# A change to a kernel

A Trainium2 kernel in Tile. Each change is traced through the code before it is run; then its result is given, and at the end why.

## The inputs

From the reference program:

~~~python
kernel_name = 'mk_conv_preact_d2_conv_nchw512_769f76'
~~~

The reference program's inputs, by name, type and shape:

~~~text
x: float32 [2, 512, 64, 64]
L0_conv_dw_w: float32 [512, 1, 3, 3]
L0_conv_dw_b: float32 [512]
L0_conv_ln_g: float32 [512]
L0_conv_ln_b: float32 [512]
L0_conv_off_w: float32 [512, 288]
L0_conv_off_b: float32 [288]
L0_conv_mask_w: float32 [512, 144]
L0_conv_mask_b: float32 [144]
L0_conv_in_w: float32 [512, 512]
L0_conv_in_b: float32 [512]
L0_conv_out_w: float32 [512, 512]
L0_conv_out_b: float32 [512]
L1_conv_Wq: float32 [64, 512]
L1_conv_Wk: float32 [64, 512]
L1_conv_Wv: float32 [512, 512]
L1_conv_align_w: float32 [64]
L1_conv_Wfc: float32 [512, 512]
L1_conv_bfc: float32 [512]
L1_conv_gamma: float32 [512]
L1_conv_beta: float32 [512]
~~~

## The kernel

This version passes the check below. Parts that the changes do not touch are left out, as marked.

~~~python
from collections import deque
from contextlib import ExitStack
from itertools import zip_longest
import concourse.bass as bass
import concourse.tile as tile
from concourse import mybir
from concourse.masks import make_identity
from concourse._compat import with_exitstack
F32 = mybir.dt.float32
I32 = mybir.dt.int32
AF = mybir.ActivationFunctionType
ALU = mybir.AluOpType
AX = mybir.AxisListType
PSUM = bass.MemoryType.PSUM
DRAM = bass.MemoryType.DRAM
P = 128
NB = 2
C = 512
KB = C // P
H = W = 64
S = H * W
# ... lines 22 to 24 left out
G = 16
# ... lines 26 to 29 left out
NCH = S // CH
ROWS = CH // W
# ... lines 32 to 35 left out
DQ = 64
# ... lines 37 to 39 left out
def general_path(ctx: ExitStack, tc: tile.TileContext, t_in: dict, out: bass.AP):
# ... lines 41 to 44 left out
    dram = ctx.enter_context(tc.tile_pool(name="dram", bufs=1, space=DRAM))
# ... lines 46 to 52 left out
    def load_w(name, cols, pool):
# ... lines 54 to 78 left out
    with ExitStack() as l0:
        wp = l0.enter_context(tc.tile_pool(name="l0w", bufs=1))
        big = l0.enter_context(tc.tile_pool(name="l0big", bufs=4))
        cv = l0.enter_context(tc.tile_pool(name="l0conv", bufs=2))
        gp = l0.enter_context(tc.tile_pool(name="l0gather", bufs=4))
        sm = l0.enter_context(tc.tile_pool(name="l0small", bufs=2))
# ... lines 85 to 105 left out
        ones = wp.tile([P, P], F32, name="ones_c")
        nc.vector.memset(ones, 1.0 / C)
        def build_table(n):
            for kb in range(KB):
                raw = []
# ... lines 111 to 237 left out
        def step(queue):
            while queue:
                try:
                    next(queue[0])
                    return
                except StopIteration:
                    queue.popleft()
# ... lines 245 to 305 left out
    with ExitStack() as l1:
        xc = l1.enter_context(tc.tile_pool(name="xc", bufs=10))
        bnp = l1.enter_context(tc.tile_pool(name="bnp", bufs=1))
        gamma = load("L1_conv_gamma", [P, KB], None, bnp)
        beta = load("L1_conv_beta", [P, KB], None, bnp)
        bst = bnp.tile([P, KB, NB * NCH, 6], F32, name="bst")
        last = []
        with ExitStack() as at:
            aw = at.enter_context(tc.tile_pool(name="l1w", bufs=1))
            kv = at.enter_context(tc.tile_pool(name="l1kv", bufs=1))
            wk2 = at.enter_context(tc.tile_pool(name="l1work", bufs=2))
            ps = at.enter_context(tc.tile_pool(name="l1ps", bufs=2, space=PSUM))
            wq = load_w("wqT", DQ, aw)
            wk = load_w("wkT", DQ, aw)
            wfc = load_w("wfcT", C, aw)
            al = load("L1_conv_align_w", [DQ, 1], None, aw)
            bfc = load("L1_conv_bfc", [P, KB], None, aw)
            ones = aw.tile([P, P], F32, name="ones_k")
            nc.vector.memset(ones, 1.0)
            nmz = aw.tile([P, 4, DQ + 1], F32, name="nmz")
            nc.vector.memset(nmz, 0.0)
            wv = xc.tile([P, KB, C], F32, tag="xc", name="wv")
            nc.sync.dma_start(wv, t_in["L1_conv_Wv"].rearrange("(kb p) m -> p kb m", p=P))
            wc = aw.tile([P, KB, C], F32, name="wc")
            for cb in range(KB):
                pw = ps.tile([P, C], F32, tag="mm", name="pw")
                for kb in range(KB):
                    nc.tensor.matmul(
                        pw, wv[:, kb, cb * P : (cb + 1) * P], wfc[:, kb, :],
                        start=(kb == 0), stop=(kb == KB - 1),
                    )
                nc.scalar.copy(wc[:, cb, :], pw)
            for n in range(NB):
# ... lines 339 to 346 left out
                for ch in range(NCH):
# ... lines 348 to 354 left out
                    xs.append(xt)
                    pk = ps.tile([P, CH], F32, tag="mm", name="pk")
                    for kb in range(KB):
                        nc.tensor.matmul(
                            pk[:DQ, :], wk[:, kb, :], xt[:, kb, :], start=(kb == 0), stop=(kb == KB - 1)
                        )
                    nc.scalar.activation(kT[:DQ, ch * CH : (ch + 1) * CH], pk[:DQ, :], AF.Tanh)
                    for sub in range(4):
                        pv = ps.tile([P, C], F32, tag="av", bufs=4, name="pv")
                        for kb in range(KB):
                            nc.tensor.matmul(
                                pv, xt[:, kb, sub * P : (sub + 1) * P], wc[:, kb, :],
# ... lines 367 to 369 left out
                def queries(qb):
# ... lines 371 to 378 left out
                    mx = wk2.tile([P, 4, NCH], F32, name="mx")
                    for qi in range(4):
                        for j in range(NCH):
# ... lines 382 to 391 left out
                    nc.scalar.copy(q[DQ : DQ + 1, :], pn[DQ : DQ + 1, :])
                    return q
                q = queries(0)
                for qb in range(NCH):
                    qn = queries(qb + 1) if qb + 1 < NCH else None
                    av = [ps.tile([P, CH], F32, tag="av", bufs=4, name=f"av{cb}") for cb in range(KB)]
                    tot = wk2.tile([P, CH], F32, name="tot", bufs=1)
                    def probs(kt):
# ... lines 400 to 403 left out
                        if kt == 0:
                            nc.vector.tensor_copy(tot, e)
                        else:
                            nc.vector.tensor_add(tot, tot, e)
# ... lines 408 to 418 left out
                    nc.tensor.matmul(pr, ones, tot, start=True, stop=True)
# ... lines 420 to 422 left out
                    for cb in range(KB):
# ... lines 424 to 430 left out
                        nc.vector.scalar_tensor_tensor(
                            ct[:, cb, :], pf, bfc[:, cb : cb + 1], ct[:, cb, :], ALU.add, ALU.add
                        )
                        nc.vector.bn_stats(bst[:, cb, n * NCH + qb, :], ct[:, cb, :])
                    if n + 1 < NB:
                        nc.sync.dma_start(c0_d[qb], ct)
                    else:
                        last.append(ct)
                    q = qn
        fin = l1.enter_context(tc.tile_pool(name="fin", bufs=4))
# ... lines 441 to 450 left out
        for n in reversed(range(NB)):
            for ch in range(NCH):
                xr = fin.tile([P, KB, CH], F32, name="xr")
                nc.sync.dma_start(xr, x1_d[n][ch])
                if n + 1 < NB:
                    ct = fin.tile([P, KB, CH], F32, name="cr")
                    nc.scalar.dma_start(ct, c0_d[ch])
                else:
                    ct = last[ch]
# ... lines 460 to 467 left out
PR, PC = 4, 8
# ... lines 469 to 472 left out
NW = 25
NSEQ = NB * NCH
SUM_MAX = 1e20
NG = S // P // 4
SLOTS = 7 * (NG + 1)
LEAD = 4
SCORE_MAX = 6.0
@with_exitstack
def kernel_body(ctx: ExitStack, tc: tile.TileContext, t_in: dict, out: bass.AP):
    nc = tc.nc
    keep = ctx.enter_context(tc.tile_pool(name="keep", bufs=1))
    far = keep.tile([P, NSEQ], F32, name="far")
    sums = keep.tile([P, 2, 4 * G], F32, name="sums")
    nc.vector.memset(sums, 0.0)
    al = keep.tile([DQ, 2], F32, name="al_f")
    nc.gpsimd.dma_start(al[:, 0:1], t_in["L1_conv_align_w"])
    nc.vector.tensor_reduce(al[:, 1:2], al[:, 0:1], AX.X, ALU.max, apply_absolute_value=True)
    nc.vector.memset(al[:, 0:1], 1.0 / SCORE_MAX)
    window_path(tc, t_in, out, far, sums)
    with tc.tile_pool(name="flag", bufs=1) as fp, tc.tile_pool(name="flagps", bufs=1, space=PSUM) as fps:
# ... lines 493 to 498 left out
        nc.vector.tensor_reduce(sm1, sums, AX.XY, ALU.max)
# ... lines 500 to 512 left out
    with tc.If(again > 0):
        general_path(tc, t_in, out)
@with_exitstack
def window_path(ctx: ExitStack, tc: tile.TileContext, t_in: dict, out: bass.AP, far: bass.AP, sums: bass.AP):
    nc = tc.nc
    x_v = t_in["x"].rearrange("n (cb p) h w -> n p cb (h w)", p=P)
    out_v = out.rearrange("n (cb p) h w -> n p cb (h w)", p=P)
    const = ctx.enter_context(tc.tile_pool(name="wconst", bufs=1))
    dram = ctx.enter_context(tc.tile_pool(name="wdram", bufs=1, space=DRAM))
    x1_d = [dram.tile([NCH, P, KB, CH], F32, name=f"wx1_{n}") for n in range(NB)]
# ... lines 523 to 530 stand in the diff
        return t
    def load_w(name, cols, pool, **kw):
        return load(name, [P, KB, cols], t_in[name].rearrange("(kb p) m -> p kb m", p=P), pool, **kw)
    gmat = load("gmat", [P, P])
    ident = const.tile([P, P], F32, name="ident")
    make_identity(nc, ident)
    eps = const.tile([P, 1], F32, name="eps")
    nc.vector.memset(eps, EPS)
    stats2 = [const.tile([P, KB, NCH, 6], F32, name=f"stats2_{n}") for n in range(NB)]
# ... lines 540 to 565 left out
    def group_norm(mv, k, small, psum):
        result = []
        for _ in group_norm_steps(mv, k, small, psum, result):
            pass
        return result
    with ExitStack() as l0:
        wp = l0.enter_context(tc.tile_pool(name="w0w", bufs=1))
        io = l0.enter_context(tc.tile_pool(name="w0io", bufs=1))
        cv = l0.enter_context(tc.tile_pool(name="w0conv", bufs=1))
        sm = l0.enter_context(tc.tile_pool(name="w0small", bufs=1))
        ps = l0.enter_context(tc.tile_pool(name="w0ps", bufs=4, space=PSUM))
        xt_d = [dram.tile([WIN, WIN, C], F32, name=f"xt_{n}") for n in range(NB)]
# ... lines 578 to 589 left out
        nc.sync.dma_start(in_w, t_in["L0_conv_in_w"].rearrange("(kb p) m -> p kb m", p=P))
        in_b = load("L0_conv_in_b", [P, KB], t_in["L0_conv_in_b"].rearrange("(kb p) -> p kb", p=P), wp)
# ... lines 592 to 598 left out
        nc.sync.dma_start(om_w0, t_in["om_w"].rearrange("(kb p) m -> p kb m", p=P))
        om_b0 = cv.tile([P, 3 * GP], F32, tag="dT", name="om_b_sb", bufs=2)
        nc.sync.dma_start(om_b0, t_in["om_b"].partition_broadcast(P))
# ... lines 602 to 604 left out
        out_w = load_w("L0_conv_out_w", C, wp)
        out_b = load("L0_conv_out_b", [P, KB], None, wp)
        wv = cv.tile([P, KB, C], F32, tag="dT", name="wv", bufs=2)
        nc.sync.dma_start(wv, t_in["L1_conv_Wv"].rearrange("(kb p) m -> p kb m", p=P))
        wf = [io.tile([P, C], F32, tag="res", name="wf", bufs=4) for _ in range(KB)]
        for kb in range(KB):
            nc.sync.dma_start(wf[kb], t_in["wfcT"][kb * P : (kb + 1) * P, :])
        ones = wp.tile([P, P], F32, name="ones_c")
        nc.vector.memset(ones, 1.0 / C)
# ... lines 614 to 623 left out
        edge = io.tile([P, ROWS + 2, W], F32, name="raw", bufs=3).rearrange("p r c -> p (r c)")[:, :C]
        nc.sync.dma_start(edge, t_in["L0_conv_in_b"].partition_broadcast(P))
        nc.vector.tensor_scalar(edge, edge, -1.0, None, ALU.mult)
        def border():
            for n in range(NB):
# ... lines 629 to 632 left out
        def image_stats(n):
            mv = sm.tile([P, KB, 2], F32, name="gn_mv")
            room = [early[:, 0], early[:, 1], io.tile([P, CH], F32, name="xraw")] if n else []
            pieces, ahead = deque((kb, h) for kb in range(KB) for h in range(NCH)), deque()
            def refill():
                while len(ahead) < 3 and pieces:
                    k2, h2 = pieces.popleft()
                    ahead.append(room[len(pieces) % 3])
# ... lines 641 to 644 left out
            for kb in range(KB):
                st = sm.tile([P, NCH, 6], F32, name="gn_st")
                for h in range(NCH):
                    if n == 0:
                        t = img[kb][:, h * CH : (h + 1) * CH]
                    else:
                        refill()
                        t = ahead.popleft()
# ... lines 653 to 662 left out
        def project(i):
            n, ch = divmod(i, NCH)
# ... lines 665 to 667 left out
            raws = deque()
            def read(kb):
                if i < 3:
                    raws.append(img[kb][:, lo * W : hi * W].rearrange("p (r c) -> p r c", c=W))
                else:
                    t = io.tile([P, ROWS + 2, W], F32, name="raw", bufs=3)
                    nc.sync.dma_start(t[:, : hi - lo, :].rearrange("p r c -> p (r c)"), x_v[n, :, kb, lo * W : hi * W])
                    raws.append(t[:, : hi - lo, :])
# ... lines 676 to 680 left out
            if ch == NCH - 1:
                nc.gpsimd.memset(xn[:, :, ROWS + 1, :], 0.0)
            for kb in range(KB):
                nc.scalar.activation(
                    xn[:, kb, r0 : r0 + hi - lo, :], raws.popleft(),
# ... lines 686 to 690 left out
            for t in range(ROWS // 2):
# ... lines 692 to 699 left out
                nc.scalar.copy(xj, pq)
# ... lines 701 to 704 left out
        def features(i):
# ... lines 706 to 716 left out
            for kb in range(KB):
                for tap in (0, 2, 3, 4, 5, 6, 7, 8):
                    dst, src, wt = tap_of(kb, tap)
                    nc.vector.scalar_tensor_tensor(dst, src, wt, dst, ALU.mult, ALU.add)
                    if tap < 8:
                        yield
                if kb == 1:
                    if i == 1:
                        tot = io.tile([P, ROWS + 2, W], F32, name="raw", bufs=3).rearrange("p r c -> p (r c)")[:, :CH]
                    else:
                        tot = sm.tile([P, CH], F32, tag="tot", name="tot")
                    nc.gpsimd.tensor_add(tot, a[:, 0, :], a[:, 1, :])
                elif kb > 1:
                    nc.gpsimd.tensor_add(tot, tot, a[:, kb, :])
                yield
            def mean_over_c(tot):
                p = ps.tile([P, CH], F32, tag="mm", name="p_mean")
                nc.tensor.matmul(p, ones, tot, start=True, stop=True)
                return p
            mu = mean_over_c(tot)
            yield
            nc.vector.tensor_sub(a, a, mu.unsqueeze(1).to_broadcast([P, KB, CH]))
            f = cv.tile([P, KB, CH], F32, tag="feat", name="feat")
            for kb in range(KB):
                nc.scalar.activation(f[:, kb, :], a[:, kb, :], AF.Square)
                if kb == 1:
                    sq = sm.tile([P, CH], F32, tag="tot", name="sq")
# ... lines 744 to 748 left out
            rstd = sm.tile([P, CH], F32, tag="tot", name="rstd")
# ... lines 750 to 762 left out
        def weights(i):
# ... lines 764 to 817 left out
            at = sm.tile([P, G, 4, 32], F32, tag="tx", name="at")
# ... lines 819 to 829 left out
        def fetch(i, s):
            if i >= NSEQ:
                return
            n, ch = divmod(i, NCH)
            t = io.tile([P, PX, C], F32, name="patch", bufs=2)
            for p in range(PX):
                nc.sync.dma_start(
                    t[:SN, p, :], xt_d[n][ch * ROWS + PR * s : ch * ROWS + PR * s + SY, PC * p : PC * p + SX, :]
                )
            patches[i, s] = t
        def sample(i):
            n, ch = divmod(i, NCH)
            at = [awT[32 * t : 32 * t + NW].rearrange("w g (c s r p) -> w c r g s p", c=2, s=2, r=PR) for t in range(4)]
            for d0 in range(0, PR * PC, 4):
# ... lines 844 to 850 left out
                copy = nc.vector.tensor_copy if i == NSEQ - 1 and d0 % PC else nc.scalar.copy
# ... lines 852 to 858 left out
            for s in range(2):
                xp = patches.pop((i, s))
                for cb in range(KB):
# ... lines 862 to 867 left out
                    for q in range(4):
# ... lines 869 to 872 left out
                        copy = nc.vector.tensor_copy if i == NSEQ - 1 and q % 2 else nc.scalar.copy
# ... lines 874 to 904 left out
        def period(y, v, m, w, f, g, p, more, last):
# ... lines 906 to 942 left out
            for k, steps in enumerate((1, 2, 2, 2)):
                p()
                w(steps)
                if k == 0:
                    if last:
# ... lines 948 to 952 left out
                if k < 3 and (k or not last):
# ... lines 954 to 959 left out
        def next_to_last(y, v, m, w):
# ... lines 961 to 967 left out
            for _ in range(4):
# ... lines 969 to 977 left out
        def last_period(y, v, m, _):
# ... lines 979 to 981 left out
            for steps in (2, 2, 2, 1):
                m(2)
                y(steps)
                next(norm, None)
            for _ in range(8):
                m()
                next(norm, None)
            for _ in norm:
                pass
        def value_weights():
            for cb in range(KB):
                pw = ps.tile([P, C], F32, tag="mm", name="pw")
                for kb in range(KB):
                    nc.tensor.matmul(
                        pw, wv[:, kb, cb * P : (cb + 1) * P], wf[kb], start=(kb == 0), stop=(kb == KB - 1)
                    )
                t = io.tile([P, C], F32, tag="xj", name="wc_part", bufs=2)
                nc.scalar.copy(t, pw)
# ... lines 1000 to 1012 left out
        later, y, f = image_stats(1), Chain(sample, NSEQ), Chain(features, 2)
        def more():
            next(later, None)
        with tc.manual_schedule():
            p0, p1, p2 = [Chain(project, i) for i in range(3)]
            f0, f1, v, products = Chain(features, 0), Chain(features, 1), Chain(weights, 0), value_weights()
# ... lines 1019 to 1029 left out
            next(products)
            p1()
            f1(2)
            next(products)
# ... lines 1034 to 1046 left out
            next(products)
# ... lines 1048 to 1054 left out
            fetch(0, 0)
            fetch(0, 1)
# ... lines 1057 to 1072 left out
            next(products)
            run(output_bias())
            v()
            for i in range(NSEQ):
                if i == NCH - 3:
                    run(later)
                    for k, name in enumerate(("wkT", "wqT", "wkT")):
                        nc.sync.dma_start(wkq[:, :, k, :], t_in[name].rearrange("(kb p) m -> p kb m", p=P))
                    for h in range(2):
                        nc.sync.dma_start(al[h * DQ : (h + 1) * DQ, :], t_in["L1_conv_align_w"])
                w, m, g = Chain(weights, i + 1), Chain(sample, i), Chain(features, i + 3)
# ... lines 1084 to 1090 left out
    with ExitStack() as l1, tc.manual_schedule():
        HC = C // 2
        HQ = CH // 2
        ring = l1.enter_context(tc.tile_pool(name="w1ring", bufs=38, reuse_waits="tile"))
        bnp = l1.enter_context(tc.tile_pool(name="w1bnp", bufs=1))
        bst = bnp.tile([P, KB, NB * NCH, 6], F32, name="bst")
# ... lines 1097 to 1099 left out
        def piece(name, shape=(P, 2, CH)):
            return ring.tile(list(shape), F32, tag="r", name=name)
        kept = {}
        waiting = deque((n, qb, h) for n in reversed(range(NB)) for qb in range(NCH) for h in range(2))
        ready = deque()
        def fetch(new):
            n, qb, h = waiting.popleft()
            xr = new("xr")
            nc.sync.dma_start(xr, x1_d[n][qb][:, 2 * h : 2 * h + 2, :])
            ct = None
            if n + 1 < NB or qb < NCH - 2:
                ct = new("cr")
                nc.sync.dma_start(ct, c_d[n][qb][:, 2 * h : 2 * h + 2, :])
            ready.append((n, qb, h, ct, xr))
        with ExitStack() as inner:
            wk = inner.enter_context(tc.tile_pool(name="w1work", bufs=1))
            ps = inner.enter_context(tc.tile_pool(name="w1ps", bufs=1, space=PSUM))
            def bank(name):
                return ps.tile([P, 4, HQ], F32, tag="A", name=name, bufs=3)
# ... lines 1119 to 1121 left out
                def tile(self, shape, dtype, tag, name):
                    return pair_bank(name)[:, 0, :]
            ones = bnp.tile([P, P], F32, name="ones_k")
            nc.vector.memset(ones, 1.0)
            def normalize(t, k0, sc, bi):
                for r in range(2):
                    k = k0 + r
                    nc.scalar.activation(
                        t[:, r, :], t[:, r, :], AF.Identity, bias=bi[:, k : k + 1], scale=sc[:, k : k + 1]
                    )
            def load_chunk(n, ch, queue, name="xt"):
                halves = [piece(name) for _ in range(2)]
# ... lines 1134 to 1136 left out
            def load_pixels(n, i, queue):
                return [load_chunk(n, 2 * i + h, queue) for h in range(2)]
            def sum_pixels(engine, pair):
                (a_lo, a_hi), (b_lo, b_hi) = pair
                s = [piece("xs") for _ in range(4)]
                engine.tensor_add(s[0], b_lo, b_hi)
                engine.tensor_sub(s[1], s[0], a_lo)
                engine.tensor_sub(s[2], a_lo, b_lo)
                engine.tensor_sub(s[3], a_hi, s[1])
                return s
            def value_output():
                t = [piece("wc") for _ in range(2)]
# ... lines 1149 to 1151 left out
            def sum_value_output(wc):
                b = [x.rearrange("p r (l c) -> p l r c", l=2) for x in wc]
                t = [piece("wcs", (P, 2, 2, HC)) for _ in range(2)]
                nc.vector.tensor_sub(t[0][:, 0], b[0][:, 1], b[0][:, 0])
                nc.vector.tensor_sub(t[0][:, 1], b[1][:, 1], t[0][:, 0])
# ... lines 1157 to 1191 stand in the diff
                for h in range(2):
                    nc.sync.dma_start(q[h * DQ : (h + 1) * DQ], q_d[n][k])
                return q
            class Chunk:
                def __init__(self, n, k):
                    self.n, self.k = n, k
# ... lines 1198 to 1203 stand in the diff
            def transform(t):
                x = blocks(t)
                nc.vector.tensor_sub(x[:, 1], x[:, 1], x[:, 0])
            def produce(c, key, g):
                h, qh = ROW[key]
                i, u = divmod(g, 2)
                p = pair_bank("pS")
                for a in range(2):
                    r = slice(a * DQ, (a + 1) * DQ)
                    nc.tensor.matmul(
                        p[:, a, :], keys[r, i, (2 * u + h) * P : (2 * u + h + 1) * P], c.q[r, qh, :], start=True, stop=True
                    )
                e = piece("e")
# ... lines 1217 to 1227 stand in the diff
                nc.vector.tensor_add(t1, t1, c.e["e3", g])
                if g < NG:
                    add_total(c, 1, t1)
            def settle(c, key, g):
                e = c.e[key, g]
                transform(e)
                if key in ("e0", "e2"):
                    add_total(c, 0, e)
# ... lines 1236 to 1247 stand in the diff
                for h in range(2):
                    c.e[f"e{2 * h + qh}", NG] = x[h]
            def norm_residual(c, qh):
                for h in range(2):
                    normalize(c.e[f"e{2 * h + qh}", NG], 2 * h, *norms[c.n])
            def scale_residual(c, qh):
                for h in range(2):
                    t = c.e[f"e{2 * h + qh}", NG]
                    nc.vector.tensor_mul(t, t, rin[:, qh, :].unsqueeze(1).to_broadcast([P, 2, CH]))
                    transform(t)
                if qh:
                    second_row(c, NG)
            def inner_sums(c, p, g):
                x = blocks(c.e[ORDER[p][0], g])
                t = wk.tile([P, 3, HQ], F32, name="tt", bufs=LEAD + 1)
                nc.vector.tensor_sub(t[:, 0], x[:, 1], x[:, 3])
# ... lines 1264 to 1270 stand in the diff
            def products(c, p, g, v, t):
                if g == 0:
                    c.acc = bank("accx"), bank("accy")
                ax, ay = c.acc
                x = blocks(c.e[ORDER[p][0], g])
                for out, blk, op, first, final in (
# ... lines 1277 to 1280 left out
                ):
                    nc.tensor.matmul(out, v[:, blk, :], op, start=(first and g == 0), stop=(final and g == NG))
            def first_copy(c):
                ax, ay = c.acc
                u = wk.tile([P, HQ], F32, name="u")
                nc.scalar.copy(u, ax[:, 0])
                return u
            def finish(c, t, ch, qh):
                nc.vector.tensor_mul(t, t, rin[:, qh, :].unsqueeze(1).to_broadcast([P, 2, CH]))
                for r in range(2):
                    cb = 2 * ch + r
                    nc.scalar.activation(t[:, r, :], t[:, r, :], AF.Identity, bias=bfc[:, cb : cb + 1])
                yield
                qb = 2 * c.k + qh
                for r in range(2):
                    nc.vector.bn_stats(bst[:, 2 * ch + r, c.n * NCH + qb, :], t[:, r, :])
                yield
                if c.n + 1 == NB and c.k + 1 == NCH // 2:
                    kept[qb, ch] = t
                else:
                    nc.sync.dma_start(c_d[c.n][qb][:, 2 * ch : 2 * ch + 2, :], t)
            def collect(c, p, u, acc):
                ax, ay = acc
                t = piece("ct")
                y = blocks(t)
                bc = [P, 2, HQ]
                nc.vector.tensor_add(y[:, 0:2], u.unsqueeze(1).to_broadcast(bc), ax[:, 1:3])
                nc.vector.tensor_add(y[:, 2:4], y[:, 1].unsqueeze(1).to_broadcast(bc), ay[:, 0:2])
                nc.vector.tensor_add(y[:, 1], y[:, 3], ay[:, 2])
                nc.vector.tensor_sub(y[:, 2:4], y[:, 2:4], ay[:, 3].unsqueeze(1).to_broadcast(bc))
# ... lines 1311 to 1314 left out
                elif p == 1:
                    nc.vector.tensor_add(t, t, m["all"])
                    yield
                    yield from finish(c, t, 0, 0)
                elif p == 2:
                    nc.vector.tensor_add(t, t, m["all"])
                    m["low"] = t
                elif p == 3:
                    nc.vector.tensor_add(t, t, m.pop("all"))
                    m["high"] = t
                elif p == 4:
                    nc.vector.tensor_add(m["low"], m["low"], t)
                    nc.vector.tensor_add(m["high"], m["high"], t)
                elif p == 5:
                    high = m.pop("high")
                    nc.vector.tensor_add(high, high, t)
                    nc.vector.tensor_add(t, t, m["low"])
                    yield
                    for _ in zip_longest(finish(c, high, 0, 1), finish(c, t, 1, 1)):
                        yield
                else:
                    nc.vector.tensor_add(t, t, m.pop("low"))
                    yield
                    yield from finish(c, t, 1, 0)
            EVENTS = {}
            for g, l in enumerate((9, 10, 12, 13, 14, 16, 17, 18)):
                EVENTS.setdefault(g - 18, []).append(("e0", g))
                EVENTS.setdefault(g - 9, []).append(("e2", g))
                EVENTS.setdefault(g, []).append(("e3", g))
                EVENTS.setdefault(l, []).append(("e1", g))
            class Attention:
                def __init__(self, n):
                    self.n = n
                    self.chunks = [Chunk(n, k) for k in range(NCH // 2)]
                    self.v, self.t, self.open, self.ends = {}, {}, [], []
                def before(self, l, c):
                    for done in self.open:
                        settle(*done)
                    self.open = []
                    for key, g in EVENTS.get(l, ()):
                        produce(c, key, g)
                        self.open.append((c, key, g))
                def sums(self, s):
                    if s < NCH // 2 * SLOTS:
                        k, l = divmod(s, SLOTS)
                        self.t[s] = inner_sums(self.chunks[k], *divmod(l, NG + 1))
                def fetch(self, s):
                    if s < NCH // 2 * SLOTS:
                        self.v[s] = load_values(self.n, *divmod(s % SLOTS, NG + 1))
                def at(self, l, c, s):
                    if l in (-7, 8):
                        load_residual(c, int(l > 0))
                    if l in (-3, 11):
                        norm_residual(c, int(l > 0))
                    if l in (5, 23):
                        spread_total(c, int(l > 5))
                        scale_residual(c, int(l > 5))
                    if l in (7, 25):
                        nc.vector.reciprocal(rin[:, int(l > 7), :], rin[:, int(l > 7), :])
                    if l in (6, 24):
                        self.sums(s + 2)
                    if 30 <= l < 31 + NG:
                        nc.vector.tensor_add(c.e["e3", l - 30], c.e["e0", l - 30], c.e["e3", l - 30])
                    if 40 <= l < 41 + NG:
                        nc.vector.tensor_sub(c.e["e2", l - 40], c.e["e2", l - 40], c.e["e3", l - 40])
                def slot(self, s):
                    k, l = divmod(s, SLOTS)
                    c = self.chunks[k]
                    nxt = self.chunks[k + 1] if k + 1 < NCH // 2 else None
                    self.fetch(s + 3)
                    if l % (NG + 1) == 0 and self.ends:
                        next(self.ends[-1], None)
                    self.before(l, c)
                    if nxt and l >= 43:
                        if l == 43:
                            nxt.q = load_queries(self.n, k + 1)
                        self.before(l - SLOTS, nxt)
                        self.at(l - SLOTS, nxt, s)
                    self.at(l, c, s)
                    if l + LEAD not in (8, 26):
                        self.sums(s + LEAD)
                    if l in (4, 22):
                        total(c, int(l > 4))
                    p, g = divmod(l, NG + 1)
                    products(c, p, g, self.v.pop(s), self.t.pop(s))
                    for e in self.ends[:-1] if g == 0 else self.ends:
                        next(e, None)
                    if g == NG:
                        self.ends = self.ends[-1:] + [collect(c, p, first_copy(c), c.acc)]
                def rest(self):
# ... lines 1405 to 1434 stand in the diff
                for k in range(KB):
                    nc.vector.bn_aggr(mv[:, k, :], stats2[1][:, k, :, :].rearrange("p a b -> p (a b)"))
                yield
                yield from group_norm_steps(mv, KB, bnp, Bank(), norms[1])
            norms = [norm0, []]
            later = second_norm()
            for x in pixels[0]:
                for h in range(2):
# ... lines 1443 to 1477 stand in the diff
                            nc.tensor.matmul(
                                pk[:, h, :], wkq[:, kb, h : h + 2].rearrange("p h d -> p (h d)"),
                                pixels[i][h][kb // 2][:, kb % 2, :], start=(kb == 0), stop=(kb == KB - 1),
                            )
                    qt = piece("qt", (P, CH))
                    for h in range(2):
                        rk, rq = slice(h * DQ, (h + 1) * DQ), slice((1 - h) * DQ, (2 - h) * DQ)
                        nc.scalar.activation(qt[rq], pk[rq, h, :], AF.Tanh)
                        nc.scalar.activation(keys[rk, i, :], pk[rk, h, :], AF.Tanh)
# ... lines 1487 to 1540 stand in the diff
                            pixels[0] = load_pixels(n + 1, 0, nc.sync)
                        if l == 49:
                            wc = value_output()
                        if l == 51:
                            wcs = sum_value_output(wc)
                        if l in (52, 53):
                            for h in range(2):
# ... lines 1548 to 1555 stand in the diff
            fetch(lambda name: fin.tile([P, 2, CH], F32, tag="f", name=name))
        bmv = bnp.tile([P, KB, 2], F32, name="bmv")
        for kb in range(KB):
            nc.vector.bn_aggr(bmv[:, kb, :], bst[:, kb, :, :].rearrange("p a b -> p (a b)"))
        bsc = bnp.tile([P, KB], F32, name="bsc")
# ... lines 1561 to 1566 left out
        while ready:
            n, qb, h, ct, xr = ready.popleft()
            ct = kept.pop((qb, h)) if ct is None else ct
# ... lines 1570 to 1576 left out
            if waiting:
                fetch(piece if len(waiting) % 4 else lambda name: fin.tile([P, 2, CH], F32, tag="f", name=name))
def _arrays(inputs):
# ... lines 1580 to 1590 left out
    d["wqT"], d["wkT"], d["wfcT"] = (a[f"L1_conv_{k}"].T for k in ("Wq", "Wk", "Wfc"))
# ... lines 1592 to 1602 left out
def kernel(**inputs):
# ... lines 1604 to 1610 left out
    out = nc.dram_tensor("out_0", (NB, C, H, W), F32, kind="ExternalOutput").ap()
# ... lines 1612 to 1615 left out
~~~

## The check

Each version is built for the chip and then run in the instruction-level simulator with its race detector on. The run must end, and the outputs must be finite and agree with the reference within bounds. A version can fail by a data race, a semaphore race, a deadlock, NaN or inf, wrong values, a read of memory that it has not written, or a refusal by the build. The simulator fills memory that was never written with NaN and refuses most reads of bytes that still belong to an earlier tile. Tile gives a tile its slot at its first write; tiles of one tag take their slots in the order in which the code first writes them, while other ready work may be reordered; a deadlock over slots is found when the kernel is built.

## Change 1, to the kernel above

~~~diff
--- before.py
+++ after.py
@@ -523,8 +523,8 @@
     c_d = [dram.tile([NCH, P, KB, CH], F32, name=f"wc{n}") for n in range(NB)]
     wc_d = dram.tile([P, KB, C], F32, name="wvfc")
     q_d = [[dram.tile([DQ, 2, CH], F32, name=f"wq{n}_{k}") for k in range(NCH // 2)] for n in range(NB)]
-    v_d = [[[dram.tile([P, 7, P], F32, name=f"wv{n}_{g}_{j}") for j in range(7)] for g in range(NG)] for n in range(NB)]
-    w_d = [dram.tile([P, 7, P], F32, name=f"ww{j}") for j in range(7)]
+    v_d = [[dram.tile([7, P, 7, P], F32, name=f"wv{n}_{g}") for g in range(NG)] for n in range(NB)]
+    w_d = dram.tile([7, P, 7, P], F32, name="ww")
     def load(name, shape, src=None, pool=const, **kw):
         t = pool.tile(shape, F32, name=f"{name}_sb", **kw)
         nc.sync.dma_start(t, t_in[name] if src is None else src)
@@ -1157,35 +1157,36 @@
                 nc.vector.tensor_sub(t[1][:, 0], b[1][:, 1], b[0][:, 1])
                 nc.vector.tensor_sub(t[1][:, 1], t[0][:, 1], b[1][:, 0])
                 return t
-            def forms(raw, store):
-                for j in (0, 3, 1, 5):
-                    nc.vector.tensor_add(raw[j][:, 1, :], raw[j][:, 1, :], raw[j][:, 3, :])
-                yield
-                def finish(j):
-                    t = raw.pop(j)
-                    nc.vector.tensor_sub(t[:, 4, :], t[:, 0, :], t[:, 1, :])
-                    nc.vector.tensor_add(t[:, 5:7, :], t[:, 4, :].unsqueeze(1).to_broadcast([P, 2, P]), t[:, 2:4, :])
-                    nc.sync.dma_start(store[j], t[:, :7, :])
-                def combine(j, a, b):
-                    raw[j] = piece("vform", (P, 8, P))
-                    nc.vector.tensor_sub(raw[j][:, :4, :], raw[a][:, :4, :], raw[b][:, :4, :])
-                nc.vector.tensor_sub(raw[3][:, :4, :], raw[3][:, :4, :], raw[5][:, :4, :])
-                combine(2, 0, 3)
-                yield
-                finish(0)
-                yield
-                combine(4, 1, 2)
-                finish(1)
-                yield
-                combine(6, 5, 2)
-                finish(3)
-                yield
-                finish(2)
-                finish(5)
-                yield
-                finish(4)
-                yield
-                finish(6)
+            def filling(even, odd, store, room=None):
+                def finish(x, at, k):
+                    if room:
+                        o = room("vsum", (P, 2, 3, P))[:, :k]
+                    else:
+                        o = wk.tile([P, 2, 3, P], F32, tag="tt", name="vsum", bufs=LEAD + 1)[:, :k]
+                    nc.vector.tensor_sub(o[:, :, 0, :], x[:, :, 0, :], x[:, :, 1, :])
+                    nc.vector.tensor_add(
+                        o[:, :, 1:3, :], o[:, :, 0, :].unsqueeze(2).to_broadcast([P, k, 2, P]), x[:, :, 2:4, :]
+                    )
+                    to = store[at : at + k].rearrange("j p b m -> p j b m")
+                    nc.sync.dma_start(to[:, :, 0:4, :], x)
+                    nc.sync.dma_start(to[:, :, 4:7, :], o)
+                for x in (even, odd):
+                    nc.vector.tensor_add(x[:, :, 1, :], x[:, :, 1, :], x[:, :, 3, :])
+                yield
+                finish(odd, 2, 2)
+                yield
+                nc.vector.tensor_sub(even[:, 1], even[:, 1], odd[:, 1])
+                yield
+                mid = piece("vform", (P, 2, 4, P))[:, :1]
+                nc.vector.tensor_sub(mid[:, 0], even[:, 0], even[:, 1])
+                yield
+                finish(even, 0, 2)
+                yield
+                finish(mid, 4, 1)
+                yield
+                nc.vector.tensor_sub(odd, odd, mid.to_broadcast([P, 2, 4, P]))
+                yield
+                finish(odd, 5, 2)
             keys = wk.tile([P, NCH // 2, CH], F32, name="keys")
             def load_queries(n, k):
                 q = wk.tile([P, 2, CH], F32, name="q")
@@ -1198,6 +1199,7 @@
                     self.e, self.tot, self.m, self.q = {}, {}, {}, None
             ROW = {"e0": (0, 0), "e1": (0, 1), "e2": (1, 0), "e3": (1, 1)}
             ORDER = (("e0", 0), ("e2", 1), ("e1", 6), ("e3", 4), ("e3", 2), ("e0", 3), ("e2", 5))
+            PLACE = (0, 2, 4, 1, 5, 3, 6)
             rin = wk.tile([P, 2, CH], F32, name="rin")
             def blocks(t):
                 return t.rearrange("p a (s q) -> p (a s) q", s=2)
@@ -1217,11 +1219,13 @@
                 nc.scalar.activation(e.rearrange("p a q -> p (a q)"), p.rearrange("p a q -> p (a q)"), AF.Exp)
                 c.e[key, g] = e
             def add_total(c, qh, t):
-                if qh in c.tot:
-                    nc.gpsimd.dma_start(c.tot[qh], t, accum_op=ALU.add)
+                parts = c.tot.setdefault(qh, [])
+                if len(parts) == 2:
+                    nc.gpsimd.dma_start(parts[0], t, accum_op=ALU.add)
+                    parts.reverse()
                 else:
-                    c.tot[qh] = piece("tot")
-                    nc.vector.tensor_copy(c.tot[qh], t)
+                    parts.append(piece("tot"))
+                    nc.gpsimd.dma_start(parts[-1], t)
             def second_row(c, g):
                 t0, t1 = c.e["e0", g], c.e["e1", g]
                 nc.vector.tensor_sub(t0, t1, t0)
@@ -1236,12 +1240,13 @@
                 if key == "e1":
                     second_row(c, g)
             def total(c, qh):
-                t = c.tot[qh]
+                t, u = c.tot[qh]
+                nc.vector.tensor_add(t, t, u)
                 nc.vector.tensor_add(t[:, 1, :], t[:, 1, :], t[:, 0, :])
                 nc.vector.tensor_add(t[:, 1, HQ:], t[:, 1, HQ:], t[:, 0, :HQ])
             def spread_total(c, qh):
                 p = pair_bank("pr")[:, 0, :]
-                nc.tensor.matmul(p, ones, c.tot.pop(qh)[:, 1, :], start=True, stop=True)
+                nc.tensor.matmul(p, ones, c.tot.pop(qh)[0][:, 1, :], start=True, stop=True)
                 nc.scalar.copy(rin[:, qh, :], p)
             def load_residual(c, qh):
                 x = load_chunk(c.n, 2 * c.k + qh, nc.sync, "xq")
@@ -1264,7 +1269,7 @@
                 nc.vector.tensor_add(t[:, 1:3], t[:, 0].unsqueeze(1).to_broadcast([P, 2, HQ]), x[:, 0:3:2])
                 return t
             def load_values(n, p, g):
-                j = ORDER[p][1]
+                j = PLACE[ORDER[p][1]]
                 t = wk.tile([P, 7, P], F32, name="v", bufs=4)
                 nc.sync.dma_start(t, v_d[n][g][j] if g < NG else w_d[j])
                 return t
@@ -1405,30 +1410,41 @@
                     for e in self.ends:
                         for _ in e:
                             pass
-            def values(n, i, t, pair, s, wc, wcs, raw):
+            def values(t, pair, s, wc, wcs, x, between):
                 cols = slice(t * P, (t + 1) * P)
                 (a_lo, a_hi), (b_lo, b_hi) = pair
                 bx, by = bank("pvx"), bank("pvy")
-                for out, a, b in (
-                    (bx[:, 0], a_lo, wc[0][:, :, :HC]), (bx[:, 1], a_hi, wc[1][:, :, :HC]), (bx[:, 2], s[1], wcs[0][:, 1]),
-                    (by[:, 0], s[3], wc[1][:, :, HC:]), (by[:, 1], s[2], wcs[1][:, 0]), (by[:, 2], s[0], wcs[0][:, 0]),
-                    (by[:, 3], b_hi, wcs[1][:, 1]),
-                ):
+                def product(out, a, b):
                     for r in range(2):
                         nc.tensor.matmul(out, a[:, r, cols], b[:, r, :], start=(r == 0), stop=(r == 1))
-                ta, tb = piece("vform", (P, 8, P)), piece("vform", (P, 8, P))
-                raw[1 if t % 2 else 0], raw[5 if t % 2 else 3] = ta, tb
-                va, vb = [x[:, :4, :].rearrange("p (k c) m -> p k (c m)", k=2) for x in (ta, tb)]
+                product(bx[:, 0], a_lo, wc[0][:, :, :HC])
+                product(bx[:, 1], a_hi, wc[1][:, :, :HC])
+                product(bx[:, 2], s[1], wcs[0][:, 1])
                 u = piece("u", (P, 4, HQ))
+                nc.scalar.copy(u[:, 0], bx[:, 0])
+                between(0)
+                product(by[:, 1], s[2], wcs[1][:, 0])
+                product(by[:, 2], s[0], wcs[0][:, 0])
+                product(by[:, 0], s[3], wc[1][:, :, HC:])
+                product(by[:, 3], b_hi, wcs[1][:, 1])
+                va, vb = [x[:, j].rearrange("p (k c) m -> p k (c m)", k=2) for j in range(2)]
                 bc = [P, 2, HQ]
-                nc.scalar.copy(u[:, 0], bx[:, 0])
                 nc.vector.tensor_add(va[:, 0], u[:, 0], bx[:, 1])
                 nc.vector.tensor_add(u[:, 1], u[:, 0], bx[:, 2])
+                between(1)
                 nc.vector.tensor_add(u[:, 2:4], u[:, 1].unsqueeze(1).to_broadcast(bc), by[:, 1:3])
                 nc.vector.tensor_add(vb, u[:, 3].unsqueeze(1).to_broadcast(bc), by[:, 0:2])
                 nc.vector.tensor_sub(va[:, 1], u[:, 2], by[:, 3])
+                between(2)
             pixels = {0: load_pixels(0, 0, nc.scalar)}
             wc = value_output()
+            weights = [piece("wform", (P, 2, 4, P)) for _ in range(2)]
+            for h in range(2):
+                for j in range(2):
+                    nc.sync.dma_start(
+                        weights[h][:, j].rearrange("p (r c) m -> p r (c m)", r=2),
+                        t_in["wfcT"].rearrange("(h r p) m -> h p r m", p=P, r=2)[h][:, :, j * HC : (j + 1) * HC],
+                    )
             pixels[1] = load_pixels(0, 1, nc.sync)
             def second_norm():
                 mv = bnp.tile([P, KB, 2], F32, name="mv2")
@@ -1443,35 +1459,26 @@
                     normalize(x[h], 2 * h, *norms[0])
             psums = {0: sum_pixels(nc.vector, pixels[0])}
             wcs = sum_value_output(wc)
+            fill = deque([filling(*weights, w_d)])
+            def step(count):
+                while fill and count:
+                    if next(fill[0], 0) == 0:
+                        fill.popleft()
+                    else:
+                        count -= 1
+            EARLY = {
+                (1, 0, 2): ("e0", 0), (1, 1, 2): ("e0", 1), (1, 2, 2): ("e0", 2), (1, 3, 2): ("e0", 3),
+                (2, 0, 2): ("e0", 4), (2, 1, 2): ("e0", 5), (2, 2, 2): ("e2", 0), (2, 3, 2): ("e2", 1),
+                (3, 0, 2): ("e0", 6), (3, 1, 0): ("e0", 7), (3, 1, 2): ("e2", 2), (3, 2, 0): ("e2", 3),
+                (3, 2, 2): ("e2", 4), (3, 3, 0): ("e2", 5), (3, 3, 1): ("e2", 6), (3, 3, 2): ("e2", 7),
+            }
             for n in range(NB):
                 at = Attention(n)
                 first = at.chunks[0]
-                pending = []
-                early_events = deque(
-                    (l, key, g) for l in range(-18, 0) for key, g in EVENTS.get(l, ())
-                )
-                def early_scores():
-                    for done in at.open:
-                        settle(*done)
-                    at.open = []
-                    if early_events:
-                        _, key, g = early_events.popleft()
-                        produce(first, key, g)
-                        at.open.append((first, key, g))
                 for i in range(NCH // 2):
                     if 0 < i < 3 or n and i == 0:
                         k = i + 1 if i else 1
-                        pixels[k] = load_pixels(n, k, nc.scalar if n else nc.sync)
-                    if i == 1:
-                        load_w = {}
-                        if n == 0:
-                            for j, hr, hc in ((0, 0, 0), (3, 0, 1), (1, 1, 0), (5, 1, 1)):
-                                load_w[j] = piece("vform", (P, 8, P))
-                                nc.sync.dma_start(
-                                    load_w[j][:, :4, :].rearrange("p (r c) m -> p r (c m)", r=2),
-                                    t_in["wfcT"].rearrange("(h r p) m -> h p r m", p=P, r=2)[hr][:, :, hc * HC : (hc + 1) * HC],
-                                )
-                            pending.append(forms(load_w, w_d))
+                        pixels[k] = load_pixels(n, k, nc.gpsimd)
                     pk = pair_bank("pk")
                     for h in range(2):
                         for kb in range(KB):
@@ -1487,54 +1494,47 @@
                     nc.scalar.activation(qt, qt, AF.Identity, scale=al)
                     for h in range(2):
                         nc.sync.dma_start(q_d[n][i][:, h, :], qt[(1 - h) * DQ : (2 - h) * DQ, :])
-                    if i == 1:
+                    if i == 0:
                         first.q = load_queries(n, 0)
-                    raw = {}
+                    if i:
+                        psums[i] = sum_pixels(nc.vector, pixels[i])
                     for t in range(4):
                         if t % 2 == 0:
-                            raw = {}
-                        values(n, i, t, pixels[i], psums[i], wc, wcs, raw)
-                        for _ in range(4 if t % 2 == 0 else 0):
-                            if pending:
-                                if next(pending[0], 0) == 0:
-                                    pending.pop(0)
+                            raw = []
+                        raw.append(piece("vform", (P, 2, 4, P)))
+                        def between(stage):
+                            event = EARLY.get((i, t, stage))
+                            if event:
+                                for done in at.open:
+                                    settle(*done)
+                                produce(first, *event)
+                                at.open = [(first, *event)]
+                            if stage:
+                                step(2)
+                        values(t, pixels[i], psums[i], wc, wcs, raw[-1], between)
+                        if t in (1, 2) and i + 1 < NCH // 2:
+                            for h in range(2):
+                                normalize(pixels[i + 1][t - 1][h], 2 * h, *norms[n])
                         if t % 2:
-                            while pending:
-                                if next(pending[0], 0) == 0:
-                                    pending.pop(0)
-                            pending.append(forms(raw, v_d[n][2 * i + t // 2]))
-                            for _ in range(4):
-                                next(pending[0], None)
-                        for _ in range({5: 1, 7: 2, 11: 2, 12: 1}.get(4 * i + t, 0) if n == 0 else 0):
-                            next(later, None)
-                        if t in (0, 1) and i + 1 < NCH // 2:
-                            for h in range(2):
-                                normalize(pixels[i + 1][t][h], 2 * h, *norms[n])
-                            if t:
-                                psums[i + 1] = sum_pixels(nc.gpsimd, pixels[i + 1])
-                        if i == 2 and t or i == 3:
-                            early_scores()
-                        if i == 3 and t > 0:
-                            early_scores()
-                    if i == 3:
-                        while early_events:
-                            early_scores()
+                            g = 2 * i + t // 2
+                            fill.append(filling(*raw, v_d[n][g], piece if g + 1 == NG else None))
+                        if i == 3 and t == 2:
+                            for s in range(3):
+                                at.fetch(s)
                     pixels.pop(i)
                     psums.pop(i)
-                at.at(-7, first, -7)
-                at.at(-3, first, -3)
-                for g in pending:
-                    for _ in g:
-                        pass
-                for done in at.open:
-                    settle(*done)
-                at.open = []
-                for s in range(3):
-                    at.fetch(s)
                 for s in range(LEAD):
                     at.sums(s)
                 for s in range(NCH // 2 * SLOTS):
+                    if s == 0:
+                        at.at(-7, first, s)
+                    if s == 2:
+                        at.at(-3, first, s)
                     at.slot(s)
+                    if s < 5:
+                        step(2)
+                    if n == 0 and s in (90, 92, 94, 96, 98, 100):
+                        next(later, None)
                     l = s - (NCH // 2 - 1) * SLOTS
                     if n + 1 < NB:
                         if l == 47:
@@ -1548,8 +1548,10 @@
                                 normalize(pixels[0][l - 52][h], 2 * h, *norms[n + 1])
                         if l == 55:
                             psums[0] = sum_pixels(nc.vector, pixels[0])
-                    elif l >= 47 and waiting:
-                        fetch(piece)
+                    elif l >= 28 and waiting:
+                        live = 6 + sum(last + g >= l for last in (18, 41, 45, 54) for g in range(NG + 1))
+                        if live + 2 * len(ready) + 2 <= 36:
+                            fetch(piece)
                 at.rest()
         fin = l1.enter_context(tc.tile_pool(name="w1fin", bufs=10, reuse_waits="tile"))
         while waiting and len(ready) < 20:
~~~

### Trace

1. Hunks in order.
- `v_d`, `w_d`: seven DRAM tiles per `g` become one `[7, P, 7, P]` tile.
- `forms` becomes `filling`: pair tiles of shape (P,2,4,P), plus `vsum` from wk tag `tt` or from the ring.
- `PLACE` maps form j to its row in the store.
- `add_total`: two ring pieces per `qh`, all writes by gpsimd DMA. `total` and `spread_total` follow.
- `values`: matmul order altered, `between` callbacks added.
- Weights are loaded early. `step` and `EARLY` replace `pending` and `early_scores`.
- Image loop: queue, `load_queries`, `sum_pixels` and `normalize` moved.
- Slot loop: residual calls, `later`, and the rule for `fetch(piece)`.

2. Store order. `raw` holds `va`=x[:,0], `vb`=x[:,1], so even = forms (0,3) and odd = (1,5). `finish(odd, 2, 2)` fills rows 2,3; even fills 0,1; mid = 0−3' = form 2 in row 4; odd minus mid gives forms 4 and 6 in rows 5,6. `PLACE = (0, 2, 4, 1, 5, 3, 6)` sends 1→2, 5→3, 3→1, 2→4, 4→5, 6→6. All seven agree with the removed algebra, and the weights load uses the same halves.

3. Is every `v_d` row written before its load? `filling` has 7 yields. Each `t` gives 4 steps, so 8 fall between two appends and each filling drains before the next pair ends. At i=3, t=2, `at.fetch(0..2)` reads g=0..2, drained by i=2. g=7 is appended last; its row 0 is written at the fifth `next`, inside the step after slot 2, while `self.fetch(s + 3)` reads g=7 at slot 4. `w_d` drains at i=0. Written first.

4. Queries and keys: `q_d[n][0]` is stored just before `load_queries(n, 0)` at i=0. `EARLY` for g uses keys i=g//2: (2,0,2) takes g=4, i=2; (3,0,2) takes g=6, i=3. All eight `e0` and eight `e2` appear, and the last open event settles at `before(0)`.

5. PSUM in `values`: each product closes its start/stop pair before the next begins, so the bank-wide clear of `has_written` that the Trainium skill's PSUM page states loses nothing. Vector reads one PSUM input each time.

6. `later` at s = 90..100 is l = 27..37 of chunk 1. Events for `e3` end at l=7, for `e1` at 18, `spread_total` at 5 and 23, and the next chunk's begin at 45. No `pair_bank` is taken by them in that span. Six advances, as the removed table had.

7. tag `tt`: `vsum` (P,2,3,P) is 768 floats, the same as (P,3,HQ). Fillings up to g=6 finish before `at.sums(0)`; g=7 uses the ring, so the five slots are not overcommitted.

8. Ring in the image loop: i=3, t=3, stage 1 holds pixels 4, psums 4, wc and wcs 4, raw 2, filling 3, u 1, tot 2, e 15 = 35 of 38. It fits.

9. Ring in the slots, where `add_total` now keeps two pieces. `parts.append(piece("tot"))` runs twice per `qh`. For qh=1 the calls come from `second_row`, settled from l=10 on, and both pieces stay until `spread_total` at l=23.

Count at the start of l=18.
- `e0`, `e2`, `e3` with their residual NG tiles: 9+9+9 = 27. `e0` is needed at p=5, `e2` at p=6, `e3` at p=3 and 4.
- `e1`: made at l = 9,10,12,13,14,16,17, so 7, plus its NG tile loaded at l=8: 8. Sum 35.
- `m["all"]` from p=0, held until p=3 pops it: 36. Its assignment is in left-out lines, but p=1 reads it and p=3 pops it.
- tot for qh=1: 2. Sum 38.

The ring has `bufs=38`. Before the change tot was 1, giving 37.

10. What is first written next? `slot(18)` begins with `if l % (NG + 1) == 0 and self.ends:` `next(self.ends[-1], None)`, which starts `collect` for p=1. Its `t = piece("ct")` is written by the vector `tensor_add` on `y[:, 0:2]`. That is tile 39. The old count made it exactly 38.

11. Can some tile be released ahead of it? The earliest dying tile is `e1` g=0, last read by `products(c, 2, 0, ...)` on TensorE in this same slot. Those products take new slots: `c.acc = bank("accx"), bank("accy")`, tag A with `bufs=3`. p=1 holds two, so p=2's `accx` gets the third and `accy` must wait for p=1's `accx`. Its remaining reader is the blocked `collect`, through `ax[:, 1:3]`.

Does any `accy` product read `e1`? The op list is left out, but seven outputs take four blocks of x and three of `t`, and `ax` has only three outputs, so at least one x block goes to `ay`. Then `e1` g=0 stays held.

12. Other releases: tot goes only at l=23, `m["all"]` at p=3, and `e1` NG at l=26. All lie behind the blocked vector instruction or the blocked matmul in order. For comparison, the old overflow came one tile later: `e1` g=7 as tile 39, written by ScalarE, waiting for `e1` g=0. There `collect` had its slot, the banks came free and products could run. That wait ended; this one closes a cycle: vector `ct` → ring slot → `e1` g=0 → `accy` → `accx` of p=1 → vector `ct`.

13. Remaining: `fetch(piece)` is bounded by `live`, but only from l=28. `total` sums both parts, and the order of accumulating DMAs against `total` and the in-place edits of `e` falls to Tile's tracked dependences. The skill's DMA page warns of lost accumulates without a semaphore wait; Tile places those waits. No value error appears.

14. Weighing: indexing, write order and arithmetic close. The second tot piece takes the one spare ring slot that `collect` needed at l=18 of the first chunk, and the wait is circular, so the forecast is a deadlock found at build. The doubt left lies in the unseen product list and the lines after `collect`'s adds.

Verdict before the run: it deadlocks (chance of passing: 36 in 100).

### Result

The version deadlocked.

~~~text
DeadlockException: Deadlock detected!
Tile ct_8392 (needed by I-8393, InstTensorTensor from kernel.py::1312) is waiting for a slot of tag 'r' of pool 'w1ring' (bufs=38); all of that tag's slots are held by ct_8210, e_7383, e_7428, e_7477, e_7525, e_7602, e_7646, e_7694, e_7742, e_7811, e_7832, e_7862, e_7886, e_7913, e_7940, e_7957, e_7977, e_8008, e_8035, e_8060, e_8088, e_8112, e_8130, e_8155, e_8176, e_8218, e_8242, e_8280, e_8301, e_8322, e_8355, e_8376, tot_8237, tot_8259, xq_7997, xq_7998, xq_8192, xq_8193.
Tile v_8418 (needed by I-8419, InstDMACopy from kernel.py::1274) is waiting for a slot of tag 'v' (without tag= or offset=, a tile's tag is its name) of pool 'w1work' (bufs=4); all of that tag's slots are held by v_8334, v_8350, v_8367, v_8390.
Tile accy_8410 (needed by I-8414, InstMatmult from kernel.py::1287) is waiting for a slot of tag 'A' of pool 'w1ps' (bufs=3); all of that tag's slots are held by accx_8223, accx_8409, accy_8224.
If the tiles on a line above must be live at the same time, raise bufs= for their tag or give some of them another tag.
  line 1614, in kernel: with tile.TileContext(nc) as tc:
~~~

## Trying a fix

Steps 9 to 11 found this fault. The list for tag `r` is their 38: 31 `e`, four `xq`, `tot_8237`, `tot_8259` and `ct_8210`. `ct_8392` is the 39th, and the three slots of tag `A` close the cycle. A repair must free a slot at l=18; the second `xq` pair, unused until l=23, can come later.

~~~diff
--- before.py
+++ after.py
@@ -1368,7 +1368,7 @@
                         self.v[s] = load_values(self.n, *divmod(s % SLOTS, NG + 1))
                 def at(self, l, c, s):
-                    if l in (-7, 8):
+                    if l in (-7, 20):
                         load_residual(c, int(l > 0))
-                    if l in (-3, 11):
+                    if l in (-3, 22):
                         norm_residual(c, int(l > 0))
                     if l in (5, 23):
~~~

At l=18 the ring then holds 36, `ct` makes 37 and the last `e1` 38. By l=20 two `e1` tiles are done, so 36 plus the two `xq` pieces is again 38. Normalizing at l=22 still precedes `scale_residual` at 23 and `inner_sums` at 24. Both `tot` pieces stay. The margin is zero, and later slots or the second image may hide another shortage. Chance of passing: 77 in 100.

The patched version passed the check.

The run confirms that 38 slots suffice once the second `xq` pair comes at l=20; the patched version was not run on a chip. The patch cures the fault and keeps both `tot` pieces. It gives up lead: the load now stands 3 slots before `scale_residual`, not 15. "unused until l=23" is false: the failing version normalized the pair at l=11, `if l in (-3, 11):`. The zero margin at l=18 and l=20 is counted, not measured.

## Why change 1 failed

Tile's slot check, known from the message, decides the case: a tile needs a free slot at its first write, and the wait must not depend on the instruction that waits. Before the change, one `tot` piece per `qh` left the last slot to `collect`, whose reads then freed the PSUM banks for the p=2 products. That those products hold `e1` g=0 is likely; their list is left out.

On a chip. The build stops while the instructions are being ordered, so no program exists and nothing reaches a chip.

The trace in hindsight. The forecast of a deadlock was right; steps 10 and 11 decided it, and their chain holds. One detail of steps 9 and 12 is false: only the piece that `total` calls `t` stays until `spread_total` at l=23, while the other is last read by `nc.vector.tensor_add(t, t, u)` in `total` at l=22. Both are still held at l=18, so the count stands. Step 10 also says that `slot(18)` begins with the `if`; `self.fetch(s + 3)` stands before it, but takes no slot of the ring.

Step 11 rested on the left-out product list, arguing that some `accy` product reads `e1`. The message fits this but does not print that operand. Step 9 took the `m["all"]` assignment from left-out lines; the held `ct_8210` supports it. Step 12's account of the old overflow remains an inference. The `accum_op` order in step 13 stands unchanged in the patched version, which passed.

To carry over. When a change raises the number of tiles of one tag that are live at once, count the live tiles at each first write near the peak, and follow whether the next release depends, directly or through another tag such as PSUM banks, on the instruction that waits.
